# A change to a kernel

A Trainium2 kernel in raw Bass for eight cores. Each change is traced through the code before it is run; then its result is given, and at the end why.

## The inputs

The reference program's inputs, by name, type and shape, before any split over the cores:

~~~text
x: float32 [32, 128, 128]
ctx_1024: float32 [32, 120, 128]
itok_BxS2_0_2047: int32 [32, 120]
mask_SxS2_ik1: int32 [128, 120]
mask_1x1xSxS2_ik0: int32 [1, 1, 128, 120]
L0_xattn_Wq: float32 [128, 128]
L0_xattn_bq: float32 [128]
L0_xattn_Wk: float32 [128, 128]
L0_xattn_bk: float32 [128]
L0_xattn_Wv: float32 [128, 128]
L0_xattn_bv: float32 [128]
L0_xattn_Wp: float32 [128, 128]
L0_xattn_bp: float32 [128]
L0_ffn_fast_b: float32 [16, 16]
L0_ffn_w_fc: float32 [512, 128]
L0_ffn_w_proj: float32 [128, 512]
L0_ffn_u: float32 [512, 16]
L0_ffn_v: float32 [16, 128]
L0_ffn_gate: float32 []
L1_xattn_Wq: float32 [128, 128]
L1_xattn_Wk: float32 [128, 128]
L1_xattn_Wv: float32 [128, 128]
L1_ffn_Wg: float32 [128, 8]
L1_ffn_gamma: float32 [8, 128]
L1_ffn_beta: float32 [8, 128]
L1_ffn_W1: float32 [8, 128, 512]
L1_ffn_b1: float32 [8, 512]
L1_ffn_W2: float32 [8, 512, 128]
L1_ffn_b2: float32 [8, 128]
L2_xattn_Wq: float32 [8, 8]
L2_xattn_Wk: float32 [8, 8]
L2_xattn_Wv: float32 [8, 8]
L2_xattn_Wo: float32 [128, 128]
L2_xattn_bo: float32 [128]
L2_ffn_norm_g: float32 [128]
L2_ffn_norm_b: float32 [128]
L2_ffn_slot_g: float32 [128]
L2_ffn_slot_b: float32 [128]
L2_ffn_scale: float32 [1]
L2_ffn_slot_embeds: float32 [16, 64, 128]
L2_ffn_Wg: float32 [16, 128, 256]
L2_ffn_bg: float32 [16, 256]
L2_ffn_Wu: float32 [16, 128, 256]
L2_ffn_bu: float32 [16, 256]
L2_ffn_Wd: float32 [16, 256, 128]
L2_ffn_bd: float32 [16, 128]
L3_xattn_Wq: float32 [128, 128]
L3_xattn_bq: float32 [128]
L3_xattn_Wk: float32 [128, 128]
L3_xattn_bk: float32 [128]
L3_xattn_Wv: float32 [128, 128]
L3_xattn_bv: float32 [128]
L3_xattn_Wo: float32 [128, 128]
L3_xattn_bo: float32 [128]
L3_ffn_scale: float32 [128]
L3_ffn_centroids: float32 [8, 128]
L3_ffn_up_w: float32 [8, 128, 512]
L3_ffn_down_w: float32 [8, 256, 128]
~~~

## The kernel

This version passes the check below. Parts that the changes do not touch are left out, as marked.

~~~python
from contextlib import ExitStack
import numpy as np
import concourse.bass as bass
from concourse import mybir
F32 = mybir.dt.float32
BF16 = mybir.dt.bfloat16
F16 = mybir.dt.float16
I32 = mybir.dt.int32
ALU = mybir.AluOpType
ACT = mybir.ActivationFunctionType
AX = mybir.AxisListType
NCORES = 8
NBATCH, N, D = 32, 128, 128
S2 = 120
NB = NBATCH // NCORES
T = NB * N
H, HD = 16, 8
E1, F1 = 8, 512
E2, SL2, F2 = 16, 64, 256
NS = E2 * SL2
# ... lines 21 to 24 left out
WS = 16.0
# ... lines 26 to 39 left out
KEEP, N_KEEP = columns(rank=E1, selh=H, sel=E1, v1=D, wg1=E1, gamma=E1, beta=E1, b2=E1, b1=4 * E1, norm_g=1,
                       norm_b=1, slot_g=1, slot_b=1, scale3=1, bd=E2, cent=E3, bgu=4 * E2, bq3=1, bk3=1)
# ... lines 42 to 49 left out
per("a1", mv=9, rs=3, xn=3 * NB, xn_ps=3, xnt=3, xb=1, kv_ps=2, k=2, vv=1, kexp=1, kn=3, q_ps=1, q=3, exp=1, qk=3,
    kvs_ps=2, qt_ps=1, kvm=1, qt=1, num_ps=2, o=3, ot_ps=1, ot=1, proj_ps=1, x=2, h_ps=4, relu=4, sq=4, dn_ps=1,
    v1_ps=1, v1_sb=1, t_ps=1, t_sb=1, s_ps=1, nm=2, p=1, pt_ps=1, pt=1, pv_ps=1, done=1)
per("at", mv=3, rs=1, xn=NB, xn_ps=2, xnt=2, xb=1, q_ps=2, qh=2, ql=2, qx_ps=2 * NK, qe=NK // 2 + NK, qf=NK // 2, s1_ps=NB * NJ, mx=NB * (NJ + 1),
    mxt_ps=NB, nh=NB, nm=NB, s2_ps=UNITS, exp=2 * UNITS, etl=UNITS - LAST, etd=LAST, pv_ps=UNITS, on=2 * NB, ot_ps=3, ot=3, proj_ps=3, done=3)
per("mn", mv=4, rs=2, xh=NB, xh_ps=1)
per("my", xn=NB)
per("m1", xx=1, xn_ps=1, xht=2, xlo=1, sc_ps=1, top=22, e2=1, cw_ps=1, cwt=1, cb_ps=E1, cbc=E1, ring=4 * E1,
# ... lines 58 to 64 stand in the diff
CHUNK, PIECE = 2048, 512
SPLIT = 3 * E2 * F2 + 2 * E3 * F3 + E3 * F3
PIECES = SPLIT // PIECE
PREP = dict(
    pool=("ones", "k2l", "va2", "va2", "betas", "wpj", "slot_rs", "slot_xn", "w1g", "va3", "va3", "w1g"),
# ... lines 70 to 73 left out
    tensor=("tiny_ps", "a1w_ps", "sums_ps", "low_ps", "bda_ps", "o2_ps", "betar_ps", "k3_ps", "ke2_ps", "ke2_ps", "beta_ps", "ke2_ps", "ke2_ps",
            "ke3_ps", "ke3_ps", "ke3_ps", "ke3_ps", "v3_ps", "set_ps", "set_ps"))
def pieces(e, c):
    counts = {(i, j): 2 if j == 2 else 1 for i in range(1, E1 + 1) for j in range(4) if (i, j) > (1, 0)}
    first = sum(n for step, n in counts.items() if step < (e, c))
# ... lines 79 to 87 stand in the diff
    def v(name, k):
        return PER[name] * RUN.get(stage, {}).get(name[:2], 0) + k
    return v
def build(nc, t, out):
    ctx = ExitStack()
    with ctx:
# ... lines 94 to 97 left out
        sem = semaphores("", PER)
# ... lines 99 to 109 left out
        WG = sb("WG", [D, E2, F2])
        WU = sb("WU", [D, E2, F2])
        WD = sb("WD", [128, E2, F2 // 128, D])
# ... lines 113 to 116 left out
        SET = sb("SET", [D, NS])
# ... lines 118 to 143 left out
        BUS = sb("BUS", [128, 2 * E2])
# ... lines 145 to 148 left out
        SGB = sb("SGB", [D, 2])
# ... lines 150 to 154 left out
        ONB = sb("ONB", [2, 128], BF16)
# ... lines 156 to 158 left out
        X = sb("X", [128, NB, D])
# ... lines 160 to 162 left out
        VA = dict(a2=sb("VA2", [S2, NB, H, 2 * (HD + 1)], F16), a3=sb("VA3", [S2, NB, H, 2 * (HD + 1)], F16))
# ... lines 164 to 192 left out
        R1 = aa(0, 1024, 2, T)
        R2 = aa(1024, 2048, 4, T)
# ... lines 195 to 202 left out
        MHT = sb("MHT", [128, NB, D])
        CWT = sb("CWT", [2 * E1, T], F16)
        MF = sb("MF", [128, 2, NB])
        SMALL = sb("SMALL", [128, 13, NB, E1])
# ... lines 207 to 210 left out
        CBC = ma(0, 2048, 4, T)
        HID = ma(4480, 2048, 4, T)
        YT = aa(0, 512)
        ACC = ma(6656, 512, NB, N)
        SLS = ma(0, 4096).bitcast(F16).rearrange("p (e a n) -> p e a n", e=E2, a=2)
        SLT = [m.rearrange("p (a n) -> p a n", a=2) for m in (ANT[:, :, :].rearrange("p b n -> p (b n)"), ma(6176, 512))]
        ES = ma(0, 8 * NB * (D + 1), 8, NB, D + 1)
# ... lines 218 to 224 stand in the diff
        MXS = ma(6688, 512, NB, N)
        NMT = ma(6688, 256).bitcast(BF16)
        NMB = ED[4]
        CTT = aa(0, 4096, 8, NB * N).rearrange("p k (b n) -> p k b n", b=NB)
        HLF = SMALL[:, 0:1].rearrange("p a b e -> p (a b e)")[:, 0:2 * NB].rearrange("p (b a) -> p b a", b=NB)
        MX4 = SM4[:, 0, :]
        MXH = SM4[:, 1, :].bitcast(BF16)[:, 0:NB]
# ... lines 232 to 255 left out
        def piece(p):
# ... lines 257 to 263 left out
            dst = whole[:, n * p:n * p + n, :]
# ... lines 265 to 276 left out
        ABS = SET[:, :].rearrange("p (a f) -> p a f", a=2)
        HALF = aa(3584, 1024, 2, F0)
        SCL = [m[:, :, :].rearrange("p b n -> p (b n)") for m in (MH, MHT)]
# ... lines 280 to 289 left out
        PS = ctx.enter_context(nc.psum_tensor("PS", [128, 8, 512], F32))
        def bank(k, lo=0, hi=512, rows=128):
            return PS[0:rows, k, lo:hi]
        def half4(k):
            return PS[:, k, 0:2 * N].rearrange("p (b n) -> p b n", b=2)
# ... lines 295 to 301 stand in the diff
        def _(pool):
            def rstd(v, fam, j=0):
                if fam == "mn":
                    pool.wait_ge(sem["mn_mv"], v("mn_mv", 3))
# ... lines 306 to 310 left out
            pool.memset(ONB[:, :], 1.0)
# ... lines 312 to 320 left out
            pool.tensor_tensor(X[:, :, :], X[:, :, :], BC[:, BP0, :].unsqueeze(1).to_broadcast([128, NB, D]),
                               ALU.add).then_inc(sem["a1_xb"], 1)
            def split(stage, src):
                high, low = (VA[stage][:, :, :, at:at + HD].rearrange("p b h d -> p (b h) d") for at in (0, HD + 1))
# ... lines 325 to 328 left out
                pool.tensor_tensor(low, src, high, ALU.subtract).then_inc(by(made), 1)
            pool.wait_ge(loaded["ct"], 16)
            pool.wait_ge(*ready("k2h"))
            pool.tensor_tensor(KHL["a2"][:, 1, :], CT[:, :, :].rearrange("p b n -> p (b n)"), KHL["a2"][:, 0, :],
                               ALU.subtract).then_inc(by("k2l"), 1)
# ... lines 334 to 336 left out
            def step(ins):
                own[0] += 1
                ins.then_inc(chain["pool"], 1)
                pool.wait_ge(chain["pool"], own[0])
# ... lines 341 to 347 left out
            w, half, scale = mid("pj"), HALF[:, 1, :], SCL[1]
# ... lines 349 to 352 left out
            pool.tensor_tensor(WPJ[:, :, :].rearrange("p c d -> p (c d)"), half, scale, ALU.mult).then_inc(by("wpj"), 1)
# ... lines 354 to 370 left out
            def attention(stage, bias):
# ... lines 372 to 374 left out
                pool.tensor_tensor(X[:, :, :], X[:, :, :], BC[:, bias, :].unsqueeze(1).to_broadcast([128, NB, D]),
                                   ALU.add).then_inc(sem["at_xb"], 1)
                for u in range(UNITS - LAST):
# ... lines 378 to 380 left out
                    pool.tensor_tensor(ETL[u % 3][0:S2], ET[u % 2][0:S2], ETH[u % 3][0:S2], ALU.subtract).then_inc(sem["at_etl"], 1)
            def m1():
# ... lines 383 to 386 left out
                for s in range(M1N):
                    if s == 3:
                        pool.wait_ge(sem["my_xn"], v("my_xn", NB))
                        pool.tensor_tensor(X[:, :, :], X[:, :, :], AN[:, :, :], ALU.add).then_inc(sem["m1_xx"], 1)
            def m2():
                v = turn("m2")
                rstd(v, "mn")
                for s in range(M2N):
# ... lines 395 to 401 left out
                    if j == 0 and 0 <= k < 8:
                        pool.wait_ge(sem["m2_high"], v("m2_high", k + 1))
                        dst = SLS[:, 2 * k:2 * k + 2, :, :]
                        pool.tensor_tensor(dst[:, :, 1, :], SLT[k % 2], dst[:, :, 0, :], ALU.subtract).then_inc(sem["m2_low"], 1)
                    e, j = divmod(s - M2E, 3)
                    n = 2 * e + j - 1
                    if j < 2 and 0 <= n < 2 * E2:
                        pool.wait_ge(sem["m2_high"], v("m2_high", 8 + n + 1))
                        dst = HTS[n // 2 % 2][:, n % 2, :, :]
                        pool.tensor_tensor(dst[:, 1, :], HT[n // 2 % 2][:, n % 2, :], dst[:, 0, :], ALU.subtract).then_inc(sem["m2_low"], 1)
            def m3():
                v = turn("m3")
                rstd(v, "mn")
                for s in range(M3N):
                    if s == 3:
                        pool.wait_ge(sem["my_xn"], v("my_xn", NB))
                        pool.tensor_tensor(X[:, :, :], X[:, :, :], AN[:, :, :], ALU.add).then_inc(sem["m3_xx"], 1)
                    n, j = divmod(s - 11, 2)
                    n -= 1
                    if j == 0 and 0 <= n < 2 * E3:
                        pool.wait_ge(sem["m3_high"], v("m3_high", n + 1))
                        pool.tensor_tensor(HMS[n % 4][:, 1, :], HM[n % 2], HMS[n % 4][:, 0, :], ALU.subtract).then_inc(sem["m3_low"], 1)
# ... lines 424 to 429 left out
        def _(act):
            def copy(dst, src, name):
                act.activation(dst, src, ACT.Copy).then_inc(sem[name], 1)
# ... lines 433 to 439 left out
            act.activation(kq, kq, ACT.Exp).then_inc(sem["a1_kexp"], 1)
# ... lines 441 to 449 left out
            act.activation(QK[:, 0, :, :], QK[:, 0, :, :], ACT.Exp).then_inc(sem["a1_exp"], 1)
# ... lines 451 to 454 left out
            act.activation(HALF[:, 1, :], SCL[1], ACT.Copy, scale=0.5).then_inc(by("half"), 1)
# ... lines 456 to 488 left out
            act.activation(AQT[:, :, :], bank4(1), ACT.Copy, scale=float(D) ** -0.5).then_inc(sem["a1_t_sb"], 1)
# ... lines 490 to 499 left out
            for k in range(2):
                act.wait_ge(*ready("set_ps", k + 1))
                act.activation(SET[:, 512 * k:512 * k + 512], bank(5 + k), ACT.Identity, bias=SGB[:, 1:2],
                               scale=SGB[:, 0:1]).then_inc(by("set"), 1)
            def attention(stage):
                v = turn(stage)
                def after(name, k=1):
                    act.wait_ge(sem["at_" + name], v("at_" + name, k))
# ... lines 508 to 532 left out
                for u in range(UNITS):
# ... lines 534 to 537 left out
                    act.activation(ET[u % 2][0:S2].rearrange("p (a h) n -> p a (h n)", a=2), src, ACT.Exp,
                                   scale=float(HD) ** -0.5).then_inc(sem["at_exp"], 1)
# ... lines 540 to 543 left out
                    act.activation(ETH[u % 3][0:S2].rearrange("p (a h) n -> p a (h n)", a=2), src, ACT.Exp,
                                   scale=float(HD) ** -0.5).then_inc(sem["at_exp"], 1)
# ... lines 546 to 551 left out
            def m1():
                v = turn("m1")
                for s in range(M1N):
# ... lines 555 to 559 left out
                    if s >= 11:
# ... lines 561 to 572 left out
                        for p in pieces(e, c):
# ... lines 574 to 576 left out
                            act.activation(high_half, src, ACT.Copy, scale=WS).then_inc(by("wh"), 1)
                        if (e, c) == (1, 0):
                            act.wait_ge(sem["m1_top"], v("m1_top", 14))
                            act.activation(SM4[:, 3, :], SM4[:, 2, :], ACT.Exp).then_inc(sem["m1_e2"], 1)
                        if (e, c) == (2, 0):
                            act.wait_ge(sem["m1_cw_ps"], v("m1_cw_ps", 1))
                            copy(CWT[:, :], bank(3, 0, T, 2 * E1), "m1_cwt")
# ... lines 584 to 589 left out
            def m2():
                v = turn("m2")
                def after(name, k=1):
                    act.wait_ge(sem["m2_" + name], v("m2_" + name, k))
                for s in range(M2N):
                    if s == 0:
                        act.wait_ge(sem["mn_xh_ps"], v("mn_xh_ps", 1))
                        act.activation(MHT[:, :, :], bank4(0), ACT.Identity, bias=vec("norm_b"),
                                       scale=vec("norm_g")).then_inc(sem["m2_xpt"], 1)
                    e, j = divmod(s - M2E, 3)
                    n = 2 * e + j - 1
                    if j < 2 and 0 <= n < 2 * E2:
                        after("ht", n + 1)
                        if n >= 4:
                            after("dn_ps", n // 2 - 1)
                        act.activation(HTS[n // 2 % 2][:, n % 2, 0, :], HT[n // 2 % 2][:, n % 2, :], ACT.Copy).then_inc(sem["m2_high"], 1)
                    if 0 <= e < E2 and j < 2:
# ... lines 607 to 613 stand in the diff
                        after("dn_ps", f + 1)
                        if f >= 4:
                            after("es_ps", f // 2 - 1)
                        act.activation(EO[f // 2 % 2][:, :, SL2 * (f % 2):SL2 * (f % 2) + SL2],
                                       bank(6, 0, 256).rearrange("p (b s) -> p b s", b=NB), ACT.Identity, scale=WS ** -2,
                                       bias=vec("bd", f)).then_inc(sem["m2_eo"], 1)
                    if j == 1 and e % 2 == 0 and 4 <= e <= E2 + 2:
# ... lines 621 to 623 left out
                        copy(ES[:, k, :, 0:D], bank4(7), "m2_es")
                    k, j = divmod(s - 2, 2)
                    if j == 0 and 0 <= k < 8:
                        after("mx", k + 1)
                        if k >= 5:
                            after("pd_ps", k - 4)
                        for b in range(NB):
                            last = act.activation(ED[k % 5][:, b, :], bank(LOGITS[k % 4], 128 * b, 128 * b + 128), ACT.Exp,
                                                  bias=NM2[:, k, b:b + 1], accum_out=ZZ2[:, k, b:b + 1])
                        last.then_inc(sem["m2_ex"], 1)
                    k, j = divmod(s - 7, 2)
                    if j == 0 and 0 <= k < 8:
                        after("pd_ps", k + 1)
                        if k >= 2:
                            after("sl_ps", k - 1)
                        copy(PD[k % 2][:, :, :], bank4(TURNED), "m2_pd")
                    k, j = divmod(s - 11, 2)
# ... lines 641 to 660 stand in the diff
                for s in range(M3N):
                    if s == 4:
                        act.wait_ge(sem["mn_xh_ps"], v("mn_xh_ps", 1))
                        act.activation(MHT[:, :, :], bank4(1), ACT.Copy, scale=vec("scale3")).then_inc(sem["m3_xpt"], 1)
                        act.activation(SQT[:, :, :], bank4(1), ACT.Square, scale=vec("scale3")).then_inc(sem["m3_xpt"], 1)
                        act.activation(MHS[:, 0, :], bank(1), ACT.Copy, scale=vec("scale3")).then_inc(sem["m3_xpt"], 1)
                    if s == 8:
                        act.wait_ge(sem["m3_oh_ps"], v("m3_oh_ps", 1))
                        copy(OHT[0:E3, :], bank(3, 0, T, E3), "m3_oht")
                    e, j = divmod(s - 11, 4)
                    if 0 <= e < E3 and j % 2 == 0:
# ... lines 672 to 675 left out
                        act.activation(SG[n % 2], bank(UPS[2 * n % 5]), ACT.Tanh, scale=0.5 / WS).then_inc(sem["m3_silu"], 1)
                    n, j = divmod(s - 11, 2)
# ... lines 678 to 683 left out
                    if s == M3N - 3:
                        act.wait_ge(sem["m3_dn_ps"], v("m3_dn_ps", 2 * E3))
                        act.activation(YT3[:, :, :], bank4(4), ACT.Copy, scale=0.5 * WS ** -2).then_inc(sem["m3_yt"], 1)
# ... lines 687 to 692 left out
        def _(dve):
            own = [0]
            def step(ins):
                own[0] += 1
                ins.then_inc(chain["vector"], 1)
                dve.wait_ge(chain["vector"], own[0])
            def stats(v, fam, j, x, eps=None, begun=False):
# ... lines 700 to 709 left out
                if fam == "mn":
                    dve.tensor_scalar(MF[:, 0, :], AMV[:, :, 1], 1.0 + eps, eps * LN_EPS, ALU.mult,
                                      ALU.add).then_inc(sem["mn_mv"], 1)
                dve.tensor_scalar(AVE[:, :], AMV[:, :, 1], LN_EPS, None, ALU.add).then_inc(sem[f"{fam}_mv"], 1)
# ... lines 714 to 718 left out
            def low(k):
                dve.wait_ge(*ready("w1h", k + 1))
                half = slice(E1 // 2 * k, E1 // 2 * k + E1 // 2)
                dve.tensor_tensor(W1S[:, half, F1:2 * F1], W1G, W1S[:, half, 0:F1], ALU.subtract).then_inc(by("w1l"), 1)
            def a1():
                v = turn("a1")
                x = X
                def after(name, k=1):
                    dve.wait_ge(sem["a1_" + name], k)
# ... lines 728 to 735 left out
                dve.tensor_tensor(kq, bank4(3, 128, S2), BC[0:S2, BK0, :].unsqueeze(1).to_broadcast([S2, NB, D]),
                                  ALU.add).then_inc(sem["a1_k"], 1)
                after("k", 1)
                step(dve.tensor_reduce(high, heads, AX.X, ALU.max))
                dve.tensor_tensor(heads, heads, high.unsqueeze(2).to_broadcast([S2, 64, HD]), ALU.subtract).then_inc(sem["a1_k"], 1)
                after("kv_ps", 2)
                dve.wait_ge(*ready("ones"))
                dve.tensor_tensor(VV[0:S2, :, 0:D], bank4(0, 128, S2), BC[0:S2, BV0, :].unsqueeze(1).to_broadcast([S2, NB, D]),
                                  ALU.add).then_inc(sem["a1_vv"], 1)
# ... lines 745 to 747 left out
                dve.tensor_tensor(q, bank4(2), BC[:, BQ0, :].unsqueeze(1).to_broadcast([128, NB, D]), ALU.add).then_inc(sem["a1_q"], 1)
                after("q", 1)
                dve.tensor_reduce(QKM[:, 0:64], qheads, AX.X, ALU.max).then_inc(sem["a1_q"], 1)
                after("q", 2)
                dve.tensor_tensor(qheads, qheads, QKM[:, 0:64].unsqueeze(2).to_broadcast([128, 64, HD]),
                                  ALU.subtract).then_inc(sem["a1_q"], 1)
                after("kexp")
                dve.tensor_reduce(total, heads, AX.X, ALU.add).then_inc(sem["a1_kn"], 1)
# ... lines 756 to 758 left out
                dve.tensor_reduce(QKS[:, 0:64], qheads, AX.X, ALU.add).then_inc(sem["a1_qk"], 1)
# ... lines 760 to 802 left out
                dve.tensor_tensor(OO[:, :, :], OO[:, :, :], QK[:, 0, :, :], ALU.add).then_inc(sem["a1_o"], 1)
# ... lines 804 to 808 left out
                dve.scalar_tensor_tensor(WFC[:, :], bank(7), GATE, ABS[:, 0, :], ALU.mult, ALU.add).then_inc(by("wfc"), 1)
# ... lines 810 to 813 left out
                dve.tensor_tensor(x[:, :, :], bank4(3), x[:, :, :], ALU.add).then_inc(sem["a1_x"], 1)
# ... lines 815 to 825 left out
                dve.tensor_scalar(SRS, SMV[:, :, 1], LN_EPS, None, ALU.add).then_inc(by("slot_mv"), 1)
# ... lines 827 to 841 left out
                dve.scalar_tensor_tensor(KHL["a3"][:, 1, :], bank(7, 0, NB * S2), vec("bk3"), KHL["a3"][:, 0, :], ALU.add,
                                         ALU.subtract).then_inc(by("k3l"), 1)
# ... lines 844 to 848 left out
                dve.tensor_tensor(x[:, :, :], bank4(1), x[:, :, :], ALU.add).then_inc(sem["a1_x"], 1)
# ... lines 850 to 856 left out
                dve.tensor_tensor(SS[:, :, :], bank4(3, S2), MB1[:, :].unsqueeze(1).to_broadcast([128, NB, S2]),
                                  ALU.add).then_inc(sem["a1_nm"], 1)
                after("nm", 1)
                dve.tensor_reduce(NM1[:, :], SS[:, :, :], AX.X, ALU.max, negate=True).then_inc(sem["a1_nm"], 1)
                low(0)
                dve.wait_ge(*ready("v3_ps"))
                dve.tensor_tensor(V32[0:S2], bank4(4, D, S2), BC[0:S2, BV3, :].unsqueeze(1).to_broadcast([S2, NB, D]),
                                  ALU.add).then_inc(by("v3"), 1)
# ... lines 865 to 871 left out
            def attention(stage, prev):
                v = turn(stage)
                x = X
                def after(name, k=1):
                    dve.wait_ge(sem["at_" + name], v("at_" + name, k))
# ... lines 877 to 879 left out
                for h in range(2):
                    after("qh", h + 1)
                    at = slice(2 * N * h, 2 * N * h + 2 * N)
                    if stage == "a2":
                        dve.tensor_tensor(QHL[:, 1, at], bank((1, 7)[h], 0, 2 * N), QHL[:, 0, at], ALU.subtract).then_inc(sem["at_ql"], 1)
                    else:
                        dve.scalar_tensor_tensor(QHL[:, 1, at], bank((1, 7)[h], 0, 2 * N), vec("bq3"), QHL[:, 0, at], ALU.add,
                                                 ALU.subtract).then_inc(sem["at_ql"], 1)
# ... lines 888 to 897 left out
                def highest(b, r):
                    for i in (2 * r, 2 * r + 1):
                        j, n = ORDER[i], NJ * b + i
                        after("s1_ps", n + 1)
                        dve.tensor_reduce(MX[:, b, NK * j:NK * j + NK], bank(n % 2 + (6 if (b, r) == (0, 1) else 0), 0, NK * S2).rearrange("p (h k) -> p h k", h=NK),
                                          AX.X, ALU.max, negate=True).then_inc(sem["at_mx"], 1)
                highest(0, 0)
                for b in range(NB):
# ... lines 906 to 912 left out
                    dve.scalar_tensor_tensor(NMX[:, b, :], HI[:, b % 2, :], NEGL[:, :], bank(6, 0, N), ALU.mult,
                                             ALU.add).then_inc(sem["at_nm"], 1)
# ... lines 915 to 918 left out
                for u in range(UNITS - LAST, UNITS):
                    after("exp", 2 * u + 2)
                    after("pv_ps", u - 2)
                    dve.tensor_tensor(ETL[u % 3][0:S2], ET[u % 2][0:S2], ETH[u % 3][0:S2], ALU.subtract).then_inc(sem["at_etd"], 1)
# ... lines 923 to 926 left out
                dve.tensor_tensor(x[:, 0:2, :], half4(1), x[:, 0:2, :], ALU.add).then_inc(sem["at_done"], 1)
# ... lines 928 to 931 left out
                for b, k in ((2, 3), (3, 0)):
                    after("proj_ps", b)
                    dve.tensor_tensor(x[:, b, :], bank(k, 0, N), x[:, b, :], ALU.add).then_inc(sem["at_done"], 1)
# ... lines 935 to 949 left out
            def m1():
                v = turn("m1")
                x = X
                def after(name, k=1):
                    dve.wait_ge(sem["m1_" + name], v("m1_" + name, k))
# ... lines 955 to 957 left out
                for s in range(M1N):
                    head(s, v, x, 1e-6, "a1_done")
                    if s == 4:
                        after("xht", 1)
                        flat = MHT[:, :, :].rearrange("p b n -> p (b n)").bitcast(F16)
                        dve.tensor_tensor(flat[:, T:2 * T], bank(1), flat[:, 0:T], ALU.subtract).then_inc(sem["m1_xlo"], 1)
# ... lines 964 to 982 left out
                    if s == 8:
# ... lines 984 to 992 left out
                        dve.tensor_tensor(CWF[:, :, E1:2 * E1], SMALL[:, 12], CWH, ALU.subtract).then_inc(sem["m1_top"], 1)
                    if s == 9:
                        low(1)
                    for p in pieces(*divmod(s - 11, 4)):
                        dve.wait_ge(*ready("wh", p + 1))
                        src, high_half, low_half = piece(p)
                        dve.scalar_tensor_tensor(low_half, src, WS, high_half, ALU.mult, ALU.subtract).then_inc(by("wl"), 1)
                    if s >= 11 + 7 and (s - 11) % 4 == 3:
# ... lines 1001 to 1005 left out
                        dst = ACC[:, :, :].rearrange("p b n -> p (b n)") if e == 0 else YT[:, :]
                        dve.scalar_tensor_tensor(dst, bank((4, 0)[e % 2]), vec("b2", e), CBC[:, e % 4, :],
                                                 ALU.add, ALU.mult).then_inc(sem["m1_t"], 1)
                        if e:
                            after("t", e + 1)
                            dve.tensor_tensor(ACC[:, :, :].rearrange("p b n -> p (b n)"), ACC[:, :, :].rearrange("p b n -> p (b n)"),
                                              YT[:, :], ALU.add).then_inc(sem["m1_acc"], 1)
                    if s == M1N - 1:
                        after("y_ps")
                        after("xx")
                        dve.tensor_tensor(x[:, :, :], bank4(5), x[:, :, :], ALU.add).then_inc(sem["m1_done"], 1)
            def m2():
                v = turn("m2")
                x = X
                def after(name, k=1):
                    dve.wait_ge(sem["m2_" + name], v("m2_" + name, k))
                for s in (0, 2):
                    head(s, v, x, LN_EPS, None, alone=False)
                for s in range(M2N):
# ... lines 1025 to 1033 stand in the diff
                        after("lt_ps", k + 1)
# ... lines 1035 to 1043 stand in the diff
                        dve.reciprocal(RZ2[:, k, :], ZZ2[:, k, :]).then_inc(sem["m2_rz"], 1)
                    k, j = divmod(s - 9, 2)
                    if j == 0 and 0 <= k < 8:
                        after("sl_ps", k + 1)
                        if k >= 2:
                            after("low", k - 1)
# ... lines 1050 to 1068 stand in the diff
                step(last)
                for b in range(NB):
                    at = (D + 1) * (b % 2)
                    last = dve.scalar_tensor_tensor(x[:, b, :], bank(2 + b // 2, at, at + D), NR2[:, b:b + 1],
                                                    x[:, b, :], ALU.mult, ALU.add)
                last.then_inc(sem["m2_done"], 1)
            def m3():
                v = turn("m3")
                x = X
                def after(name, k=1):
                    dve.wait_ge(sem["m3_" + name], v("m3_" + name, k))
# ... lines 1080 to 1082 left out
                for s in range(M3N):
                    head(s, v, x, 1e-6, None)
                    if s == 6:
                        after("ds_ps")
                        link(dve.tensor_tensor(SMALL[:, 0], bank(2, 0, NB * E3).rearrange("p (b e) -> p b e", b=NB),
                                               CSB[:, :].unsqueeze(1).to_broadcast([128, NB, E3]), ALU.add), 1)
                        link(dve.tensor_reduce(SM4[:, 0, :], SMALL[:, 0], AX.X, ALU.min), 2)
# ... lines 1090 to 1093 left out
                        link(dve.tensor_reduce(SM4[:, 1, :], SMALL[:, 2], AX.X, ALU.max), 5)
# ... lines 1095 to 1097 left out
                        dve.tensor_tensor(MHS[:, 1, :], MHT[:, :, :].rearrange("p b n -> p (b n)"), MHS[:, 0, :],
                                          ALU.subtract).then_inc(sem["m3_top"], 1)
                    for e in range(E3):
                        if s == max(10, 11 + 4 * e - 4):
# ... lines 1102 to 1105 left out
                            dve.tensor_tensor(XM[e % 2], MHS, bank(e % 2).unsqueeze(1).to_broadcast([128, 2, T]), ALU.mult).then_inc(sem["m3_xm"], 1)
                    e, j = divmod(s - 11, 4)
                    if 0 <= e < E3 and j % 2 == 0:
# ... lines 1109 to 1115 left out
                        dve.scalar_tensor_tensor(HM[n % 2], bank(UPS[(2 * n + 1) % 5]), 1.0 / WS, SG[n % 2], ALU.mult, ALU.mult).then_inc(sem["m3_hm"], 1)
                    if s == M3N - 1:
                        after("y_ps")
                        after("xx")
                        dve.tensor_tensor(x[:, :, :], bank4(5), x[:, :, :], ALU.add).then_inc(sem["m3_out"], 1)
# ... lines 1121 to 1127 left out
        def _(pe):
# ... lines 1129 to 1142 left out
            def warm(k, n):
                for _ in range(n):
                    mm(bank(k), SELX[:, SEL_QH, 0, :], SELX[:, SEL_QH, :, :], start=True, stop=True)
            def thrice(dst, w, cols, at, src, start, stop):
                mm(dst, w[:, at:at + 128], src[:, 0, :], start=start, stop=False)
                mm(dst, w[:, at:at + 128], src[:, 1, :], start=False, stop=False)
                return mm(dst, w[:, cols + at:cols + at + 128], src[:, 0, :], start=False, stop=stop)
            def a1():
                def after(name, k=1):
                    pe.wait_ge(sem["a1_" + name], k)
# ... lines 1153 to 1166 left out
                def keys(stage, k):
                    dst = bank(KEY_BANKS[stage][k], 0, NB * S2)
                    mm(dst, SELX[:, SEL_KH, k, :], KHL[stage][:, 0, :], start=True, stop=False)
                    mm(dst, SELX[:, SEL_KL, k, :], KHL[stage][:, 1, :], start=False, stop=True).then_inc(by(f"ke{stage[1]}_ps"), 1)
# ... lines 1171 to 1269 left out
                for k, done in enumerate((3, 4)):
                    pe.wait_ge(*ready("ke2", done))
# ... lines 1272 to 1277 left out
                for k, done in enumerate((1, 2)):
                    pe.wait_ge(*ready("ke3", done))
# ... lines 1280 to 1295 left out
                def after(name, k=1):
                    pe.wait_ge(sem["at_" + name], v("at_" + name, k))
# ... lines 1298 to 1432 left out
            def m1():
                v = turn("m1")
                def after(name, k=1):
                    pe.wait_ge(sem["m1_" + name], v("m1_" + name, k))
                for s in range(M1N):
# ... lines 1438 to 1458 left out
                    if s >= 11:
                        e, c = divmod(s - 11, 4)
                        if e < E1:
# ... lines 1462 to 1468 left out
                            high, low = (W1S[:, e, F1 * l + 128 * c:F1 * l + 128 * c + 128] for l in range(2))
                            mm(bank(5 + n % 3), high, flat[:, 0:T], start=True, stop=False)
                            mm(bank(5 + n % 3), high, flat[:, T:2 * T], start=False, stop=False)
                            mm(bank(5 + n % 3), low, flat[:, 0:T], start=False, stop=True).then_inc(sem["m1_up_ps"], 1)
# ... lines 1473 to 1492 left out
                        flip(5, ACC).then_inc(sem["m1_y_ps"], 1)
            def m2():
                v = turn("m2")
                def after(name, k=1):
# ... lines 1497 to 1503 stand in the diff
                    k, j = divmod(s, 2)
                    if j == 0 and k < 8:
                        if k >= 4:
                            after("ex", k - 3)
                            after("mx", k - 3)
                        mm(bank(LOGITS[k % 4]), SET[:, 128 * k:128 * k + 128], MHT[:, :, :], start=True,
                           stop=True).then_inc(sem["m2_lt_ps"], 1)
                    k, j = divmod(s - 7, 2)
                    if j == 0 and 0 <= k < 8:
                        after("ed", k + 1)
                        if k:
                            after("pd", k)
                        flip(TURNED, ED[k % 5]).then_inc(sem["m2_pd_ps"], 1)
                    k, j = divmod(s - 9, 2)
                    if j == 0 and 0 <= k < 8:
                        after("pd", k + 1)
                        if k >= 2:
                            after("sl", k - 1)
# ... lines 1522 to 1524 left out
                    e, j = divmod(s - M2E, 3)
                    if 2 <= e <= E2 + 1 and j == 0:
                        f = e - 2
                        after("low", 8 + 2 * f + 2)
                        if f:
                            after("eo", f)
                        for c in range(2):
                            last = thrice(bank(6, 0, 256), WDS[:, f, :], F2, 128 * c, HTS[f % 2][:, c, :, :], c == 0, c == 1)
                        last.then_inc(sem["m2_dn_ps"], 1)
                    if s == M2E:
# ... lines 1535 to 1548 stand in the diff
                        after("eo", 2 * k + 2)
                        if k:
                            after("es", k)
                        flip(7, EO[k % 2]).then_inc(sem["m2_es_ps"], 1)
                    if s == M2X:
                        after("mx", 8)
                        flip(5, MXS).then_inc(sem["m2_turn_ps"], 1)
                    if s == M2X + 2:
                        after("less", 3)
# ... lines 1558 to 1575 stand in the diff
                            after("ctt", 8)
                            for b in range(NB):
                                at = (D + 1) * (b % 2)
                                last = mm(bank(2 + b // 2, at, at + D + 1), CTT[:, k, b, :], ES[:, k, b, :],
                                          start=(k == 0 and b % 2 == 0), stop=(k == 7 and b % 2 == 1))
                            last.then_inc(sem["m2_cm_ps"], 1)
            def m3():
                v = turn("m3")
                OHT = CWT.bitcast(BF16)
                def after(name, k=1):
                    pe.wait_ge(sem["m3_" + name], v("m3_" + name, k))
                def mask(e):
                    mm(bank(e % 2), IDB[0:E3, e:e + 1].to_broadcast([E3, 128]), OHT[0:E3, :], start=True,
                       stop=True).then_inc(sem["m3_mk_ps"], 1)
                for s in range(M3N):
# ... lines 1591 to 1597 stand in the diff
                        for b in range(NB):
                            dst = bank(2, E3 * b, E3 * b + E3)
                            mm(dst, MHT[:, b, :], CM2[:, :], start=True, stop=False)
                            last = mm(dst, SQT[:, b, :], ONE[:, 0:E3], start=False, stop=True)
                        last.then_inc(sem["m3_ds_ps"], 1)
                    if s == 7:
                        warm(6, 6)
# ... lines 1605 to 1610 left out
                    if s == 10:
                        for e in range(2):
                            mask(e)
                        warm(6, 5)
# ... lines 1615 to 1617 left out
                    e, j = divmod(s - 11, 4)
# ... lines 1619 to 1645 left out
        def _(sp):
            def load(name, dst):
                sp.dma_start(dst, t[name]).then_inc(loaded[name], 16)
# ... lines 1649 to 1667 left out
            sp.dma_start(out, X[:, :, :]).then_inc(sem["m3_stored"], 16)
# ... lines 1669 to 1730 left out
~~~

## The check

Each version is built for the chip and then run in the instruction-level simulator with its race detector on. The run must end, and the outputs must be finite and agree with the reference within bounds. A version can fail by a data race, a semaphore race, a deadlock, NaN or inf, wrong values, a read of memory that it has not written, or a refusal by the build. The simulator fills memory that was never written with NaN and refuses most reads of bytes that still belong to an earlier tile.

## Change 1, to the kernel above

~~~diff
--- before.py
+++ after.py
@@ -58,7 +58,7 @@
     up_ps=4 * E1, dn_ps=4 * E1, t=E1, acc=E1 - 1, y_ps=1, done=1)
 per("m2", xpt=1, lt_ps=8, ex=8, rz=8, ed=8, pd_ps=8, pd=8, sl_ps=8, sl=8,
     gu_ps=2 * E2, gelu=2 * E2, ht=2 * E2, high=8 + 2 * E2, low=8 + 2 * E2, dn_ps=E2, eo=E2, es_ps=8, es=8,
-    mx=8, turn_ps=2, less=7, nmt=2, l_ps=5, ctt=8, cm_ps=8, done=1)
+    mx=8, turn_ps=2, less=11, nmt=2, l_ps=1, ctt=8, cm_ps=8, done=1)
 per("m3", xx=1, xpt=3, ds_ps=1, top=7, oh_ps=1, oht=1, mk_ps=E3, xm=E3, up_ps=2 * E3,
     silu=2 * E3, sg=2 * E3, hm=2 * E3, high=2 * E3, low=2 * E3, dn_ps=2 * E3, yt=1, y_ps=1, out=1, stored=1)
 RUN = dict(a2=dict(at=0), a3=dict(at=1), m1=dict(mn=0, my=0), m2=dict(mn=1), m3=dict(mn=2, my=1))
@@ -79,9 +79,9 @@
     return range(min(first, PIECES), min(first + counts.get((e, c), 0), PIECES))
 M3LAG = 3
 M1N = 11 + 4 * (E1 + 1) + 2
-M2X = 17
+M2X = 16
 M2C = M2X + 4
-M2E = M2C + 8
+M2E = M2C + 6
 M2N = M2E + 3 * (E2 + 3) + 2
 M3N = 11 + 4 * E3 + 2 * M3LAG + 1
 def turn(stage):
@@ -218,7 +218,7 @@
         ED = [ma(4128 + 512 * i, 512, NB, N) for i in range(4)] + [AN]
         PD = [AQT, aa(4096, 512, NB, N)]
         GL = [m.rearrange("p (j n) -> p j n", j=2) for m in (ma(4128, 512), AN[:, :, :].rearrange("p b n -> p (b n)"))]
-        GU = ((4, 5), (0, 1))
+        GU = ((2, 3),) + ((0, 1), (4, 5)) * (E2 // 2)
         HT = [m.rearrange("p (j n) -> p j n", j=2) for m in (ma(6688, 512), ANT[:, :, :].rearrange("p b n -> p (b n)"))]
         HTS = [ma(4640 + 512 * i, 512).bitcast(F16).rearrange("p (j a n) -> p j a n", j=2, a=2) for i in range(2)]
         EO = [ma(5664 + 512 * i, 512, NB, 2 * SL2) for i in range(2)]
@@ -295,7 +295,7 @@
         def bank4(k, n=128, rows=128):
             return PS[0:rows, k, 0:4 * n].rearrange("p (b n) -> p b n", b=4)
         LOGITS, TURNED, SLOTS = (0, 1, 4, 7), 2, (3, 6)
-        OVER_SLOTS = (6, 7, 4, 5, 2, 3, 0, 1)
+        OVER_SLOTS = (4, 5, 6, 7, 0, 1, 2, 3)
         KEY_BANKS = dict(a2=(5, 4, 5, 4), a3=(5, 4, 5, 4))
         block = ctx.enter_context(nc.Block())
         @block.gpsimd
@@ -607,7 +607,7 @@
                         after("gu_ps", 2 * e + j + 1)
                         if e >= 2:
                             after("ht", 2 * (e - 2) + j + 1)
-                        act.activation(GL[e % 2][:, j, :], bank(GU[e % 2][j], 0, 256), ACT.Gelu, scale=1.0 / WS,
+                        act.activation(GL[e % 2][:, j, :], bank(GU[e][j], 0, 256), ACT.Gelu, scale=1.0 / WS,
                                        bias=vec("bgu", 2 * e + j)).then_inc(sem["m2_gelu"], 1)
                     if 2 <= e <= E2 + 1 and j == 0:
                         f = e - 2
@@ -641,20 +641,19 @@
                     if j == 0 and 0 <= k < 8:
                         after("sl", k + 1)
                         act.activation(SLS[:, 2 * k:2 * k + 2, 0, :], SLT[k % 2], ACT.Copy).then_inc(sem["m2_high"], 1)
-                    if s == M2X + 3:
+                    if s == M2X + 2:
                         after("turn_ps", 2)
                         copy(NMT[0:2, 0:T], bank(5, 0, T, 2), "m2_nmt")
-                    if 0 <= s - M2C < 8:
-                        k = OVER_SLOTS[s - M2C]
-                        if s == M2C:
+                    i, j = divmod(s - M2C, 2)
+                    if j == 0 and 0 <= i < 3:
+                        if i == 0:
                             after("l_ps")
                             after("pd_ps", 5)
                             copy(NMB[:, :, :], bank4(5), "m2_nmt")
-                        if k < 4:
-                            after("l_ps", s - M2C - 2)
-                        else:
-                            after("less", 3 + s - M2C + 1)
-                        act.activation(CTT[:, k, :, :], bank4(LOGITS[k % 4]) if k < 4 else CTT[:, k, :, :], ACT.Exp).then_inc(sem["m2_ctt"], 1)
+                        for n in ((0, 1), (2, 3), (4, 5, 6, 7))[i]:
+                            k = OVER_SLOTS[n]
+                            after("less", 3 + n + 1)
+                            act.activation(CTT[:, k, :, :], CTT[:, k, :, :], ACT.Exp).then_inc(sem["m2_ctt"], 1)
             def m3():
                 v = turn("m3")
                 OHT = CWT.bitcast(BF16)
@@ -1025,9 +1024,11 @@
                     e, j = divmod(s - M2E, 3)
                     if 0 <= e < E2 and j < 2:
                         after("gelu", 2 * e + j + 1)
+                        if e == 1:
+                            after("low", 8)
                         if e >= 2:
                             after("low", 8 + 2 * (e - 2) + j + 1)
-                        dve.scalar_tensor_tensor(HT[e % 2][:, j, :], bank(GU[e % 2][j], 256, 512), BUS[:, 2 * e + j:2 * e + j + 1],
+                        dve.scalar_tensor_tensor(HT[e % 2][:, j, :], bank(GU[e][j], 256, 512), BUS[:, 2 * e + j:2 * e + j + 1],
                                                  GL[e % 2][:, j, :], ALU.add, ALU.mult).then_inc(sem["m2_ht"], 1)
                     k, j = divmod(s - 1, 2)
                     if j == 0 and 0 <= k < 8:
@@ -1035,9 +1036,19 @@
                         if k:
                             after("mx", k)
                         dve.tensor_reduce(NM2[:, k, :], bank4(LOGITS[k % 4]), AX.X, ALU.max, negate=True)
-                        last = dve.tensor_copy(MXS[:, :, :], bank4(0)) if k == 0 else \
+                        if 2 <= k < 5:
+                            step(dve.tensor_tensor(MXS[:, :, :], CTT[:, k - 1, :, :], CTT[:, 0, :, :] if k == 2 else MXS[:, :, :], ALU.max))
+                        last = dve.tensor_copy(CTT[:, k, :, :], bank4(LOGITS[k])) if k < 4 else \
                             dve.tensor_tensor(MXS[:, :, :], bank4(LOGITS[k % 4]), MXS[:, :, :], ALU.max)
                         last.then_inc(sem["m2_mx"], 1)
+                    if s == M2X:
+                        after("turn_ps", 1)
+                        dve.tensor_reduce(MX4, bank4(5), AX.X, ALU.max, negate=True).then_inc(sem["m2_less"], 1)
+                        after("less", 1)
+                        dve.tensor_tensor(MXH, MX4, MX4, ALU.max).then_inc(sem["m2_less"], 1)
+                        after("less", 2)
+                        dve.tensor_tensor(HLF[:, :, 0], MXH, MXH, ALU.max)
+                        dve.tensor_tensor(HLF[:, :, 1], MX4, MXH, ALU.subtract).then_inc(sem["m2_less"], 1)
                     k, j = divmod(s - 3, 2)
                     if j == 0 and 0 <= k < 8:
                         after("ex", k + 1)
@@ -1050,19 +1061,13 @@
                         dve.tensor_scalar(SLT[k % 2].rearrange("p a (b s) -> p b a s", b=NB),
                                           bank4(SLOTS[k % 2]).rearrange("p b (a s) -> p b a s", a=2), vec("norm_g"), vec("norm_b"),
                                           ALU.mult, ALU.add).then_inc(sem["m2_sl"], 1)
-                    if s == M2X + 1:
-                        after("turn_ps", 1)
-                        dve.tensor_reduce(MX4, bank4(5), AX.X, ALU.max, negate=True).then_inc(sem["m2_less"], 1)
-                        after("less", 1)
-                        dve.tensor_copy(MXH, MX4).then_inc(sem["m2_less"], 1)
-                        after("less", 2)
-                        dve.tensor_copy(HLF[:, :, 0], MXH)
-                        dve.tensor_tensor(HLF[:, :, 1], MX4, MXH, ALU.subtract).then_inc(sem["m2_less"], 1)
                     if 0 <= s - M2C < 4:
-                        if s == M2C:
-                            after("nmt", 2)
-                        k = OVER_SLOTS[s - M2C]
-                        dve.tensor_tensor(CTT[:, k, :, :], bank4(LOGITS[k % 4]), NMB[:, :, :], ALU.add).then_inc(sem["m2_less"], 1)
+                        after("nmt", 2)
+                        after("ex", 8)
+                        for n in (2 * (s - M2C), 2 * (s - M2C) + 1):
+                            k = OVER_SLOTS[n]
+                            pair = (bank4(LOGITS[k % 4]), NMB[:, :, :]) if k >= 4 else (bank4(5), CTT[:, k, :, :])
+                            dve.tensor_tensor(CTT[:, k, :, :], *pair, ALU.add).then_inc(sem["m2_less"], 1)
                 after("cm_ps", 8)
                 for h in range(2):
                     last = dve.reciprocal(NR2[:, 2 * h:2 * h + 2], PS[:, 2 + h, 0:2 * (D + 1)].rearrange("p (b n) -> p b n", b=2)[:, :, D])
@@ -1497,7 +1502,7 @@
                     pe.wait_ge(sem["m2_" + name], v("m2_" + name, k))
                 for s in range(M2N):
                     if s == 0:
-                        warm(5, 9)
+                        warm(5, 4)
                         turned(0, MH, "mn_xh", v("mn_xh", 1)).then_inc(sem["mn_xh_ps"], 1)
                         pe.wait_ge(*ready("set", 2))
                         after("xpt")
@@ -1535,14 +1540,18 @@
                         pe.wait_ge(*ready("wl", PIECES))
                     if 0 <= e < E2 and j < 2:
                         if e == 0 and j == 0:
-                            after("low", 8)
-                            after("ctt", 5)
+                            after("pd", 8)
+                            after("sl", 7)
+                        if e % 2 == 0 and j == 0:
+                            after("low", e // 2 + 1)
                         if e == 1:
-                            after("ctt", 8)
+                            after("less", 5)
+                        if e == 2:
+                            after("less", 11)
                         if e >= 2:
                             after("ht", 2 * (e - 2) + j + 1)
                         for i, w in enumerate((WGS, WUS)):
-                            last = thrice(bank(GU[e % 2][j], 256 * i, 256 * i + 256), w[:, e, :], F2, 128 * j, SLS[:, e, :, :], True, True)
+                            last = thrice(bank(GU[e][j], 256 * i, 256 * i + 256), w[:, e, :], F2, 128 * j, SLS[:, e, :, :], True, True)
                         last.then_inc(sem["m2_gu_ps"], 1)
                     if j == 1 and e % 2 == 0 and 4 <= e <= E2 + 2:
                         k = (e - 4) // 2
@@ -1558,18 +1567,9 @@
                         for b in range(NB):
                             last = pe.transpose(bank(5, 128 * b, 128 * b + 128, 2), HLF[:, b, :], IDN)
                         last.then_inc(sem["m2_turn_ps"], 1)
-                    i = s - M2C
-                    if 0 <= i < 8:
-                        k = OVER_SLOTS[i]
-                        dst = bank(LOGITS[k % 4])
-                        if i == 0:
-                            after("nmt")
-                            mm(bank(5), ONB[:, :], NMT[0:2, 0:T], start=True, stop=True).then_inc(sem["m2_l_ps"], 1)
-                            after("ex", 8)
-                        if k < 4:
-                            after("less", 3 + i - 3)
-                            mm(dst, SET[:, 128 * k:128 * k + 128], MHT[:, :, :], start=True, stop=False)
-                            mm(dst, ONB[:, :], NMT[0:2, 0:T], start=False, stop=True).then_inc(sem["m2_l_ps"], 1)
+                    if s == M2C:
+                        after("nmt")
+                        mm(bank(5), ONB[:, :], NMT[0:2, 0:T], start=True, stop=True).then_inc(sem["m2_l_ps"], 1)
                     for k in range(8):
                         if s == M2E + 6 * k + 16:
                             after("es", k + 1)
@@ -1591,7 +1591,7 @@
                     if s == 5:
                         pe.wait_ge(*ready("cents", 1))
                     if s == 3:
-                        warm(5, 9)
+                        warm(5, 5)
                         turned(1, MH, "mn_xh", v("mn_xh", 1)).then_inc(sem["mn_xh_ps"], 1)
                     if s == 5:
                         after("xpt", 2)
~~~

### Trace

1. Hunks in order.
 - `per("m2")`: `less` 7 to 11, `l_ps` 5 to 1.
 - Constants: `M2X` 17 to 16, so `M2C` is 20 and `M2E` is 26 (was 29).
 - `GU` becomes per-expert: e=0 (2,3), odd (0,1), even from 2 (4,5).
 - `OVER_SLOTS`: now 4,5,6,7,0,1,2,3.
 - ACT: gelu reads `GU[e]`; the NMT copy is at s=18; exps come at s=20, 22, 24, all in place on CTT.
 - DVE: HT reads `GU[e]` and waits `low` 8 at e=1; logits 0..3 are copied to CTT; the MXS chain changes; the `less` block moves to s=16; the adds run two per s at 20..23.
 - PE: warm counts; expert waits; the second logits pass is removed; one `l_ps` matmul remains.

2. Counts. `less` is incremented three times in the s=16 block and eight times by the adds: 11. `l_ps`: one. `ctt`: 2+2+4=8. `mx`: 8. `nmt`: 2. All match the table, and m2 runs once.

3. The maximum. k=0 and k=1 copy banks 0 and 1 to CTT[0], CTT[1]. At k=2, `after("mx", 2)` precedes max(CTT[1], CTT[0]) into MXS, and `step` waits for it. k=3 adds CTT[2] and k=4 adds CTT[3], each under `after("mx", k)`; then k=4 takes bank 0 itself. k=5..7 take theirs. All eight slots enter, and `flip(5, MXS)` waits `mx` 8. The semaphore waits, not queue order, protect the read-after-write, which the Trainium skill demands even between two Vector instructions.

4. Are logits banks overwritten before the copy ends? PE at k=4 waits `mx` 1, whose increment is on the copy itself, and `ex` 1. ACT reads the bank only after `mx` k+1. Each bank's users are serial.

5. Is CTT[0..3], `aa(0,2048)`, free as early as s=1? YT at `aa(0,512)` belongs to m1; its reads feed `m1_acc`, then the flip, then `y_ps`, which DVE waits before `m1_done`. PE's m1 work also precedes `y_ps`. PD[1] starts at 4096. Some of the lines that use that arena are left out of the print, and apart from CTT's own none of the printed m2 lines touches 0..2048.

6. The s=16 block. DVE waits `turn_ps` 1; PE's flip at s=16 needs `mx` 8, made at DVE s=15. PE's earlier waits there, such as `ed` 5 and `pd` 4 at s=15, come from Pool s=11 and ACT s=13. `tensor_tensor(MXH, MX4, MX4, ALU.max)` gives the same rounding to BF16 as the copy did; HLF's two halves follow `less` 2. PE at s=18 waits `less` 3. NMT is copied at ACT s=18 and overlays MXS, which the flip behind `turn_ps` 1 has finished reading.

7. Broadcast and NMB. PE s=20 waits `nmt` 1, writes bank 5, and gives `l_ps`. ACT waits it and `pd_ps` 5, then copies into ED[4]; the flip of k=4, the only user of that slot, is over. DVE waits `nmt` 2 and `ex` 8.

8. Adds. s=20: k=4,5 from banks 0,1; s=21: k=6,7 from banks 4,7; s=22 and 23: k=0..3 from bank 5 plus CTT. Only one operand is in PSUM each time, so the Vector rule in the Trainium skill on two PSUM inputs is met. ACT at s=20 waits `less` 4,5; s=22 waits 6,7; s=24 waits 8..11. Values equal logits minus the maximum, as the removed matmul pair gave.

9. Does this cycle? DVE s=21 runs sl k=6 first, needing `sl_ps` 7 (PE s=21, needing `pd` 7 from ACT s=19) and `low` 5 (ACT high at s=19). DVE s=23 needs `sl_ps` 8, from PE s=23 with `pd` 8 at ACT s=21, and `low` 6, from high 6 at ACT s=21. ACT s=22 needs only DVE s=21; ACT s=24 needs DVE s=23. Every edge goes to an earlier or same s without returning.

10. Expert banks. e=0 writes bank 2 after `pd` 8 (last TURNED read) and bank 3 after `sl` 7; slot 6 was the last in bank 3, slot 7 being in bank 6. e=1 writes banks 0,1 after `less` 5, which follows the k=4,5 adds and, through `ex` 8, the exps. e=2 writes 4,5 after `less` 11, past bank 4 and all bank 5 reads. e=3 waits `ht` 3 and 4 for banks 0,1. Bank 7 flips start at e=4. `cm` uses 2,3 from M2E+16, after PE waited `ht` 1 and 2. Bank 6 for dn waits `low` 10, which implies `sl` 8.

11. SLS. The old `low` 8 is gone; e even waits `low` e//2+1: e=0 has slots 0,1, e=14 has `low` 8. ES chunk k ends at 516k+516, reaching into expert 2k+2; it is written behind `es_ps` at e=2k+4, when PE has passed `low` k+3. Later experts are untouched.

12. Other buffers after the removed waits. HT[1] is ANT, also SLT[0]: DVE's `low` 8 at e=1 covers it. HT[0] over NMT: `gu_ps` follows the bank 5 matmul, and matmuls complete in order. GL[1] is NMB: ACT writes at s=29, having itself waited `less` 11 at s=24. GL[0] and HTS lie over ED[0..2]: ACT waited `pd_ps` 8 at s=21. EO[1] over SLT[1]: `dn_ps` 3 needs `low` 14.

13. Could the earlier M2E reorder `high` or `low`? ACT's slot high ends at s=25; HTS high starts at s=27. Pool's slot offset is not printed, but its block stands before the HTS block, whose first trip is s=27; any offset up to 13 keeps the order.

14. Weighing: no fault was found. The riskiest new accesses are experts 0 to 2 starting before the overflow work ends, closed by `after("less", 5)`, `after("less", 11)` and `after("low", 8)`. Left uncertain are the unseen arena users and Pool's offset. The forecast is a pass.

Verdict before the run: it passes the check (chance of passing: 85 in 100).

### Result

The version passed the check. It also gave the right result on a Trainium2 chip.

## Why change 1 passed

A near version failed with a data race:

~~~text
PsumBankConflict: PSUM bank conflict (core 0): DVE READ(PS) and the earlier Activation READ(PS) both use PSUM bank 5, partitions 0-31, and nothing orders them: the earlier instruction is Activation instruction #201 and engine DVE is only synchronized with Activation instructions through #198.
Prior Instruction I-728 : ACT Activation wait:S[m2_pd_ps]>=5 out=[dt.float32@AN_set:[[512, 128], [1, 512]]] in=[dt.float32@PS_set+2560:[[4096, 128], [1, 512]], 0, 1, 0] func=ActivationFunctionType.Copy  update:S[m2_nmt]++1
[cut]
~~~

From that version to this one:

~~~diff
--- before.py
+++ after.py
@@ -296,5 +296,5 @@
             return PS[0:rows, k, 0:4 * n].rearrange("p (b n) -> p b n", b=4)
         LOGITS, TURNED, SLOTS = (0, 1, 4, 7), 2, (3, 6)
-        OVER_SLOTS = (0, 1, 4, 5, 6, 7, 2, 3)
+        OVER_SLOTS = (4, 5, 6, 7, 0, 1, 2, 3)
         KEY_BANKS = dict(a2=(5, 4, 5, 4), a3=(5, 4, 5, 4))
         block = ctx.enter_context(nc.Block())
@@ -1063,10 +1063,8 @@
                                           ALU.mult, ALU.add).then_inc(sem["m2_sl"], 1)
                     if 0 <= s - M2C < 4:
-                        after("l_ps", 1)
+                        after("nmt", 2)
                         after("ex", 8)
                         for n in (2 * (s - M2C), 2 * (s - M2C) + 1):
                             k = OVER_SLOTS[n]
-                            if n == 2:
-                                after("nmt", 2)
                             pair = (bank4(LOGITS[k % 4]), NMB[:, :, :]) if k >= 4 else (bank4(5), CTT[:, k, :, :])
                             dve.tensor_tensor(CTT[:, k, :, :], *pair, ALU.add).then_inc(sem["m2_less"], 1)
@@ -1548,5 +1546,5 @@
                             after("low", e // 2 + 1)
                         if e == 1:
-                            after("less", 7)
+                            after("less", 5)
                         if e == 2:
                             after("less", 11)
~~~

The tightest spot is PSUM bank 5 once the broadcast maximum lies in it. ACT reads it with `copy(NMB[:, :, :], bank4(5), "m2_nmt")`, and DVE reads it for k below 4 with `(bank4(5), CTT[:, k, :, :])`. Two engines reading one bank and quadrant at the same time collide: the message reports read against read, and the Trainium skill's PSUM page says reads against reads are included.

The passing version puts `after("nmt", 2)` ahead of every add, and the second `m2_nmt` increment is on that ACT copy. So none of DVE's adds can touch bank 5 until the copy has finished.

The near version waited `after("l_ps", 1)` in its place, which orders DVE behind PE's matmul, and its `OVER_SLOTS` began with 0, 1, so its first adds read bank 5. Its `after("nmt", 2)` stood at n == 2, too late. The message names exactly this: a DVE read against the Activation Copy that updates `m2_nmt`, with nothing ordering them.

Moving the slots that read banks 0 and 1 to the front also lets expert 1 start at `after("less", 5)`: 3 plus the two adds of k=4, 5. Expert 2 overwrites banks 4 and 5 only after `after("less", 11)`.

The trace in hindsight. The forecast was right. Step 7 holds the decisive line, DVE waiting `nmt` 2 before any add, but uses it for NMB and never tests DVE's bank 5 reads against ACT's copy as a bank conflict. Step 10 closes the bank reuse correctly.

Step 11 is false in "reaching into expert 2k+2": a chunk is 4 × 129 = 516 words and an expert's SLS slice 256, so chunk k ends at 516k+516. For k=7 that is 4128, past expert 15's end at 4096; for k up to 6 the words hold.

Steps 5 and 13 rested partly on left-out lines: the other arena users and Pool's offset. The result settles both doubts for the simulator, and the chip run gave the right result.

To carry over. When a change makes a second engine read a PSUM bank that another engine is copying out, check that its waits cover the copy itself, not only the matmul, since two engines' reads of one bank and quadrant collide too.
